# A change to a kernel

A Trainium2 kernel in raw Bass. Each change is traced through the code before it is run; then its result is given, and at the end why.

## The inputs

The reference program's inputs, by name, type and shape:

~~~text
x: float32 [8, 128, 128]
cond_8: float32 [8, 8]
L0_cond_W_base: float32 [128, 128]
L0_cond_b_base: float32 [128]
L0_cond_As: float32 [8, 16, 128]
L0_cond_Bs: float32 [8, 128, 16]
L0_ffn_router_w: float32 [8, 128]
L0_ffn_w1: float32 [8, 512, 128]
L0_ffn_b1: float32 [8, 512]
L0_ffn_w2: float32 [8, 128, 512]
L0_ffn_b2: float32 [8, 128]
L1_cond_W_up: float32 [8, 256, 128]
L1_cond_b_up: float32 [8, 256]
L1_cond_W_gate: float32 [8, 256, 128]
L1_cond_b_gate: float32 [8, 256]
L1_cond_W_down: float32 [8, 128, 256]
L1_cond_b_down: float32 [8, 128]
L1_ffn_Wg: float32 [128, 8]
L1_ffn_W1: float32 [8, 128, 512]
L1_ffn_b1: float32 [8, 512]
L1_ffn_W2: float32 [8, 512, 128]
L1_ffn_b2: float32 [8, 128]
~~~

## The kernel

This version passes the check below. Parts that the changes do not touch are left out, as marked.

~~~python
from contextlib import ExitStack
import numpy as np
import concourse.bass as bass
from concourse import mybir
P = 128
T, C = 1024, 128
NC = T // P
E = 8
R = 16
F = 512
NF = F // P
FW = F + NF
H = 256
# ... lines 14 to 27 stand in the diff
DIGITS = [float(NJ) ** -(s + 1) for s in range(6)] + [2.0 ** -25]
STEPS = len(DIGITS)
NEG = -3.0e38
F32 = mybir.dt.float32
BF16 = mybir.dt.bfloat16
I32 = mybir.dt.int32
I16 = mybir.dt.int16
U32 = mybir.dt.uint32
# ... lines 36 to 43 stand in the diff
    _n += _w
CONSTS = _n
BO, RT, CR, WB, LA, BB = 0, P, P + E, P + 2 * E, 2 * P + 2 * E, 3 * P + 2 * E
FIRST = BB + 1
B2R, C2R, CNR = 0, E * C, 2 * E * C
ROWS = CNR + NC * E
WU, WG, WD, BU, BG, BD = 0, H, 2 * H, 3 * H, 3 * H + 2, 3 * H + 4
CW = 3 * H + 5
def constants():
    t = np.zeros((P, CONSTS), np.float32)
    p = np.arange(P)
    def put(name, v):
        a, b = _AT[name]
        t[:, a:b] = v
    put("ident", np.eye(P))
    put("tri", p[:, None] < p[None, :])
# ... lines 60 to 70 stand in the diff
    return t
def adaln_moe(nc, xT, x, first, second, rows, w1, w2, cond_w, gate_w, v1, c1, v2, consts, out):
    with ExitStack() as ctx:
        def sb(name, shape, dt=F32):
            return ctx.enter_context(nc.sbuf_tensor(name, shape, dt))
        def sem(name):
            return ctx.enter_context(nc.semaphore(name))
        rows0 = nc.dram_tensor("rows0", (T, C), F32).ap()
        rows1 = nc.dram_tensor("rows1", (T, ROW), F32).ap()
        picked = nc.dram_tensor("picked", (K * T, C), F32).ap()
        plane = [nc.dram_tensor(f"plane{e}", (T, C), F32).ap() for e in range(PLANES)]
        bank = [ctx.enter_context(nc.psum_tensor(f"bank{i}", [P, 512], F32)) for i in range(8)]
        xT_sb = sb("xT_sb", [P, T])
# ... lines 84 to 90 left out
        bb_sb = first_sb[:, BB:BB + 1]
        b_sb = sb("b_sb", [P, C])
        w1_sb = sb("w1_sb", [P, E * FW])
        w2_sb = sb("w2_sb", [P, E * NF * C])
        b2_sb = sb("b2_sb", [P, E * C])
        cw_sb = sb("cw_sb", [P, NC, CW])
        gw_sb = sb("gw_sb", [P, P])
        v1_sb = sb("v1_sb", [P, E, F])
        c1_sb = sb("c1_sb", [P, E * NF])
# ... lines 100 to 114 stand in the diff
        m1s = sb("m1s", [P, NC, E])
        gmat = sb("gmat", [P, 2, NC, E])
        bsc = sb("bsc", [P, T])
        w_eff = sb("w_eff", [P, T])
        c_tok = sb("c_tok", [P, NC, C])
        lg = sb("lg", [P, NC, E])
        lg2 = sb("lg2", [P, NC, E])
        eq = sb("eq", [P, NC, E])
        top = sb("top", [P, K, NC])
# ... lines 124 to 152 stand in the diff
        dif2 = sb("dif2", [P, NC])
        scrap = sb("scrap", [P, 1])
        wt = sb("wt", [P, K, NC])
# ... lines 156 to 165 stand in the diff
        cols1 = xT_sb[:].bitcast(BF16).rearrange("p (s i) -> p s i", i=K * NC)
        zero = y0[:, 0:NC].rearrange("p c d -> p (c d)")
        iota_t = y0[:, NC:2 * NC].rearrange("p c d -> p (c d)")
        spread1h = [w2_sb[:, 2 * T:3 * T], w2_sb[:, 3 * T:4 * T],
                    y0[:, 2 * NC:3 * NC].rearrange("p c d -> p (c d)"), hT[:].rearrange("p r f -> p (r f)")]
        idx1f = sb("idx1f", [P, (E - PLANES) * NH])
        part = [(w1_sb, w2_sb)[e // 4][:, T * (e % 4):T * (e % 4) + T] for e in range(PLANES)]
# ... lines 173 to 175 left out
        cexp = sb("cexp", [1, NC], I32)
# ... lines 177 to 184 left out
        reached = bsc[:].bitcast(BF16)[:, 0:T]
# ... lines 186 to 195 left out
        half = sb("half", [P, NC * E], I16)
        loc1 = sb("loc1", [P, E, NC], I16)
        one1 = slot1h[:].rearrange("p s i -> p (s i)").rearrange("p (r s c) -> p r s c", r=2, c=NC)
        hlf1h = sb("hlf1h", [P, NC * E, NH], BF16)
# ... lines 200 to 212 stand in the diff
        cr2_ready, m1_ready, m1s_ready, g_ready, gmat_ready, logits = (sem(n) for n in (
            "cr2_ready", "m1_ready", "m1s_ready", "g_ready", "gmat_ready", "logits"))
        bsc_ready, w_summed, w_eff_ready, cols_ready = (sem(n) for n in (
            "bsc_ready", "w_summed", "w_eff_ready", "cols_ready"))
        hlf1h_ready, hlfv_ready = sem("hlf1h_ready"), [sem("hlfv_ready_0"), sem("hlfv_ready_1")]
# ... lines 218 to 225 stand in the diff
                             "y_ready", "y_kept", "scattered", "xa_ready"))
        PIECES = [(0, 1), (1, 4), (4, NC)]
        got_in = [sem(f"got_in_{h}") for h in range(len(PIECES))]
        x1_ready, x1_turned, x1T_ready, upgate, silu_ready, hid_ready, down, dT_ready = (sem(n) for n in (
            "x1_ready", "x1_turned", "x1T_ready", "upgate", "silu_ready", "hid_ready", "down", "dT_ready"))
        d_turned, row_ready, logits1, tanh_ready, scT_ready, s_turned, sc_ready, rows1_written = (sem(n) for n in (
            "d_turned", "row_ready", "logits1", "tanh_ready", "scT_ready", "s_turned", "sc_ready", "rows1_written"))
        enough_ready, counted, tau_ready, tau_spread, gteq_ready, prefix1, onehot1, slots1, idx1_ready = (sem(n) for n in (
            "enough_ready", "counted", "tau_ready", "tau_spread", "gteq_ready", "prefix1", "onehot1", "slots1", "idx1_ready"))
        gathered1 = [sem(f"gathered1_{e}") for e in range(E)]
        added = [sem(f"added_{e}") for e in range(E)]
        xg_turned, xgT_ready, h1_ready, h1T_ready, y1_ready, y1_kept, y1_sent = (sem(n) for n in (
            "xg_turned", "xgT_ready", "h1_ready", "h1T_ready", "y1_ready", "y1_kept", "y1_sent"))
        zero_ready, zeroed, out_ready, out_done = sem("zero_ready"), sem("zeroed"), sem("out_ready"), sem("out_done")
        part_in = [sem(f"part_in_{e}") for e in range(PLANES)]
# ... lines 241 to 258 stand in the diff
            def load(dst, src, s):
                sp.dma_start(dst, src).then_inc(s, 16)
            load(first_sb[:], first, in_first)
# ... lines 262 to 268 stand in the diff
            for g in range(2):
                sp.wait_ge(c_tok_ready, g + 1)
# ... lines 271 to 283 stand in the diff
                sp.wait_ge(x_turned, 2 * e + 2)
# ... lines 285 to 293 stand in the diff
            sp.wait_ge(x1_ready, NC)
            sp.wait_ge(zero_ready, 1)
            for e in range(PLANES):
                load(plane[e].rearrange("(p r) d -> p (r d)", p=P), zero, zeroed)
            sp.wait_ge(row_ready, NC)
            sp.wait_ge(sc_ready, 2)
            load(rows1.rearrange("(c p) d -> p c d", p=P), row[:], rows1_written)
            for e in range(PLANES):
                sp.wait_ge(added[e], 16 * NH)
                load(part[e].rearrange("p (c d) -> p c d", d=C), plane[e].rearrange("(c p) d -> p c d", p=P), part_in[e])
            for g in range(2):
                sp.wait_ge(out_ready, g + 1)
                load(out.rearrange("(c p) d -> p c d", p=P)[:, 4 * g:4 * g + 4], x1[:, 4 * g:4 * g + 4], out_done)
# ... lines 307 to 319 stand in the diff
                return bass.IndirectOffsetOnAxis(ap=idx[:, i:i + 1].bitcast(U32), axis=0)
            def gather(b):
                if b >= RING:
                    pool.wait_ge(x_turned, b - RING + 1)
# ... lines 324 to 361 stand in the diff
                      allow_small_or_imprecise_dtypes=True).then_inc(iota_ready, 1)
            def gather1(e):
                pool.wait_ge(idx1_ready, e + 1)
                for h in range(NH):
                    i = e * NH + h
                    pool.indirect_dma_start(out=xg[:, i], out_offset=None, in_=rows1,
                                            in_offset=rows_at(idx1, i)).then_inc(gathered1[e], 16)
            def add(e):
                for h in range(NH):
                    pool.wait_ge(y1_kept, NH * e + h + 1)
                    i = e * NH + h
                    pool.indirect_dma_start(out=plane[e], out_offset=rows_at(idx1, i), in_=y1[:, e % 2, h],
                                            in_offset=None).then_inc(added[e], 16)
            pool.wait_ge(hlf1h_ready, 1)
            pool.tensor_tensor(hlfv[:, :, :, 1], hlf1h[:].rearrange("p (c e) h -> p c e h", e=E),
                               const("cval").unsqueeze(2).unsqueeze(3).to_broadcast([P, NC, E, NH]), ALU.mult).then_inc(hlfv_ready[1], 1)
# ... lines 378 to 381 left out
            for e in range(PLANES):
                add(e)
# ... lines 384 to 386 left out
        def _(pe):
            ident = const("ident")
            def keep_warm(out_bank, n):
                for _ in range(n):
                    pe.matmul(out_bank[:], ones[:], ones[:].unsqueeze(1).to_broadcast([P, 4, P]), start=True, stop=True)
            pe.wait_ge(consts_ready, 1)
            keep_warm(bank[7], 6)
            pe.wait_ge(in_first, 16)
            pe.matmul(bank[0][:, 0:E], bT_sb, rt_sb, start=True, stop=True).then_inc(m1_ready, 1)
            keep_warm(bank[7], 1)
            rt_all = rt_sb.unsqueeze(1).to_broadcast([P, NC, E])
# ... lines 398 to 400 left out
            pe.matmul(bank[1][:, NC * E:2 * NC * E], bb_sb.to_broadcast([P, P]), rt_all, start=True, stop=True).then_inc(g_ready, 1)
            keep_warm(bank[7], 3)
            pe.wait_ge(in_xT, 16)
            pe.wait_ge(gmat_ready, 1)
            for c in range(NC):
                mm = pe.matmul(bank[4][:, E * c:E * c + E], xT_sb[:, P * c:P * c + P], gmat[:, 0, c], start=True, stop=True)
            mm.then_inc(logits, 1)
            pe.wait_ge(in_const, 16)
            for g in range(2):
                pe.matmul(bank[2 + g][:], wb_sb, ident.unsqueeze(1).to_broadcast([P, 4, P]), start=True, stop=False)
# ... lines 411 to 413 left out
            def project(g):
                pe.wait_ge(w_eff_ready, g + 1)
                for c in range(4 * g, 4 * g + 4):
# ... lines 417 to 478 stand in the diff
                pe.wait_ge(x1_ready, b + 1)
                if b >= 1:
                    pe.wait_ge(x1T_ready, b)
                pe.transpose(bank[0][:, 0:P], x1[:, b], ident).then_inc(x1_turned, 1)
            def up_gate(b):
# ... lines 484 to 486 left out
                for m in range(4):
                    mm = pe.matmul(bank[2 + b % 2][:, P * m:P * m + P], cw_sb[:, b, P * m:P * m + P], x1T[:, b % 2],
                                   start=True, stop=True)
                mm.then_inc(upgate, 1)
            def down1(b):
# ... lines 492 to 494 left out
                for h in range(2):
                    mm = pe.matmul(bank[4 + b % 2][:, 0:P], cw_sb[:, b, WD + P * h:WD + P * h + P],
                                   hid[:, b % 2, h], start=(h == 0), stop=(h == 1))
                mm.then_inc(down, 1)
            def turn_d(b):
# ... lines 500 to 502 left out
                pe.transpose(bank[6][:, 0:P], dT[:, P * b:P * b + P], ident).then_inc(d_turned, 1)
                mm = pe.matmul(bank[(7, 1)[b // 4]][:, P * (b % 4):P * (b % 4) + P], gw_sb[:], dT[:, P * b:P * b + P],
                               start=True, stop=True)
                if b % 4 == 3:
                    mm.then_inc(logits1, 1)
            pe.wait_ge(in_gw, 32)
# ... lines 509 to 517 left out
            for c in range(NC):
                if c % 4 == 0:
                    pe.wait_ge(scT_ready, c // 4 + 1)
                mm = pe.transpose(bank[2 + c // 4][:, P * (c % 4):P * (c % 4) + P], scT[:, P * c:P * c + P], ident)
                if c % 4 == 3:
                    mm.then_inc(s_turned, 1)
            for s in range(STEPS):
                pe.wait_ge(enough_ready, s + 1)
                pe.matmul(bank[4][:, 0:1], same[:], enough[:], start=True, stop=True).then_inc(counted, 1)
            pe.wait_ge(tau_ready, 1)
            pe.transpose(bank[5][:, 0:P], tau[:].to_broadcast([P, P]), ident).then_inc(tau_spread, 1)
# ... lines 529 to 535 left out
            pe.matmul(bank[3][:, 0:NC * E], tri[:], gteq[:, 1], start=False, stop=True).then_inc(prefix1, 1)
            def find_slots(e):
# ... lines 538 to 540 left out
                for c in range(NC):
                    mm = pe.matmul(bank[1][:, 0:2 * NH], one1[:, e % 2, :, c],
                                   hlfv[:, c, e].rearrange("p v h -> p (v h)"), start=(c == 0), stop=(c == NC - 1))
                mm.then_inc(slots1, 1)
            def turn_xg(e):
# ... lines 546 to 548 left out
                for h in range(NH):
                    mm = pe.transpose(bank[0][:, P * h:P * h + P], xg[:, e * NH + h, 0:C], ident)
                mm.then_inc(xg_turned, 1)
            def up1(e, h):
# ... lines 553 to 556 left out
                for f in range(2):
                    fc = 2 * h + f
                    mm = pe.matmul(bank[2 + u % 3][:, CAP * f:CAP * f + CAP], v1_sb[:, e, P * fc:P * fc + P],
                                   xgT[:, e % 2], start=True, stop=True)
                mm.then_inc(h1_ready, 1)
            def down_e(e):
                pe.wait_ge(h1T_ready, 4 * (e + 1))
                for h in range(NH):
                    if e >= 1:
                        pe.wait_ge(y1_ready, NH * (e - 1) + h + 1)
                    for f in range(NF):
                        mm = pe.matmul(bank[6 + h][:, 0:C], h1T[:, e % 2, f, P * h:P * h + P],
                                       v2_sb[:, e, f], start=(f == 0), stop=(f == NF - 1))
                    mm.then_inc(y1_sent, 1)
            def spread_out(e):
                for h in range(NH):
# ... lines 573 to 575 left out
                    for c in range(NC):
                        mm = pe.matmul(bank[(1, 5)[c // 4]][:, P * (c % 4):P * (c % 4) + P], spread1h[n][:, P * c:P * c + P],
                                       y1[:, e % 2, h], start=(n == 0 and c % 4 == 0), stop=(n == (E - PLANES) * NH - 1 and c % 4 == 3))
                        if n == (E - PLANES) * NH - 1 and c % 4 == 3:
                            mm.then_inc(summed, 1)
            pe.wait_ge(in_v, 16 * 2 * E)
# ... lines 582 to 610 left out
        def _(act):
            act.wait_ge(in_second, 16)
            act.wait_ge(cr2_ready, 1)
            for c in range(NC):
                act.activation(bsc[:, C * c:C * c + C], b_sb[:], ACT.Identity, scale=cr2[:, c:c + 1]).then_inc(bsc_ready, 1)
            act.wait_ge(in_const, 16)
            act.activation(cols0, const("iota").unsqueeze(2).to_broadcast([P, P, K * NC]), ACT.Copy).then_inc(cols_ready, 1)
# ... lines 618 to 623 left out
            act.wait_ge(blk1h_ready, 1)
            act.activation(blkv[:, :, 0], blk1h[:], ACT.Identity, scale=const("pcol")).then_inc(blkv_ready[0], 1)
            act.wait_ge(shift_ready, 1)
            act.activation(expd[:], shifted[:], ACT.Exp).then_inc(exp_ready, 1)
# ... lines 628 to 649 stand in the diff
                    act.wait_ge(upgate, b - 1)
                act.activation(x1T[:, b % 2], bank[0][:, 0:P], ACT.Copy).then_inc(x1T_ready, 1)
            def silu(b):
# ... lines 653 to 655 left out
                for h in range(2):
                    ins = act.activation(su[:, b % 2, h], bank[2 + b % 2][:, P * h:P * h + P], ACT.Silu,
                                         bias=cw_sb[:, b, BU + h:BU + h + 1])
                ins.then_inc(silu_ready, 1)
            def take_d(b):
                act.wait_ge(down, b + 1)
                act.activation(dT[:, P * b:P * b + P], bank[4 + b % 2][:, 0:P], ACT.Identity,
                               bias=cw_sb[:, b, BD:BD + 1]).then_inc(dT_ready, 1)
# ... lines 664 to 688 left out
            act.activation(hlfv[:, :, :, 0].rearrange("p c e h -> p (c e) h"), hlf1h[:], ACT.Identity,
                           scale=const("pcol")).then_inc(hlfv_ready[0], 1)
# ... lines 691 to 695 left out
            def gelu(e, h):
# ... lines 697 to 699 left out
                for f in range(2):
                    fc = 2 * h + f
                    act.activation(h1T[:, e % 2, fc], bank[2 + (2 * e + h) % 3][:, CAP * f:CAP * f + CAP],
                                   ACT.Gelu, bias=c1_sb[:, e * NF + fc:e * NF + fc + 1]).then_inc(h1T_ready, 1)
# ... lines 704 to 716 left out
        def _(v):
            done = [0]
            def link(ins):
                done[0] = done[0] + 1
                ins.then_inc(dve, 1)
                v.wait_ge(dve, done[0])
            def bc(ap, dim, n):
                return ap.unsqueeze(dim).to_broadcast([*ap.shape[:dim], n, *ap.shape[dim:]])
            def int_sum(out_ap, in_ap):
                with nc.allow_low_precision(reason="integers, exact in float32"):
                    return v.tensor_reduce(out_ap, in_ap, AX.X, ALU.add)
            v.memset(ones[:], 1.0).then_inc(consts_ready, 1)
            v.wait_ge(in_first, 16)
            v.tensor_scalar(cr2[:], cr_sb, LORA_SCALE, None, ALU.mult).then_inc(cr2_ready, 1)
            v.wait_ge(cr2_ready, 1)
            v.wait_ge(m1_ready, 1)
            v.tensor_tensor(m1s[:], bc(bank[0][:, 0:E], 1, NC), bc(cr2[:], 2, E), ALU.mult).then_inc(m1s_ready, 1)
            v.wait_ge(g_ready, 1)
            v.tensor_copy(gmat[:].rearrange("p v b e -> p (v b e)"), bank[1][:, 0:2 * NC * E]).then_inc(gmat_ready, 1)
            v.wait_ge(in_const, 16)
            v.tensor_copy(tri[:], const("tri"))
# ... lines 738 to 743 stand in the diff
                                 gmat[:, 1].rearrange("p c e -> p (c e)"), ALU.add))
            for k in range(K):
                src = (lg, lg2)[k]
                link(v.tensor_reduce(top[:, k], src[:], AX.X, ALU.max))
                link(v.tensor_tensor(eq[:], src[:], bc(top[:, k], 2, E), ALU.is_equal))
                link(v.tensor_tensor(eq[:], eq[:], bc(const("rev"), 1, NC), ALU.mult))
                link(v.tensor_reduce(mr[:], eq[:], AX.X, ALU.max))
                link(v.tensor_tensor(sel[:, k], eq[:], bc(mr[:], 2, E), ALU.is_equal))
# ... lines 752 to 806 stand in the diff
            link(v.tensor_scalar(den2[:], den2[:], 1.0, None, ALU.add))
            link(v.reciprocal(wt[:, 0], den2[:]))
            link(v.tensor_tensor(wt[:, 1], wt[:, 0], den[:], ALU.mult))
            v.wait_ge(in_x, 16)
            def add_first(c):
# ... lines 812 to 814 left out
                v.scalar_tensor_tensor(xa[:, c], got[:, 0, c], wt[:, 0, c:c + 1], x_sb[:, c], ALU.mult, ALU.add).then_inc(xa_ready, 1)
            def add_second(c):
                v.wait_ge(xa_ready, c + 1)
                v.scalar_tensor_tensor(x1[:, c], got[:, 1, c], wt[:, 1, c:c + 1], xa[:, c], ALU.mult, ALU.add).then_inc(x1_ready, 1)
            def gate_up(b):
# ... lines 820 to 822 left out
                for h in range(2):
                    ins = v.scalar_tensor_tensor(hid[:, b % 2, h], bank[2 + b % 2][:, P * (2 + h):P * (3 + h)],
                                                 cw_sb[:, b, BG + h:BG + h + 1], su[:, b % 2, h], ALU.add, ALU.mult)
                ins.then_inc(hid_ready, 1)
# ... lines 827 to 839 left out
            for g in range(2):
                v.wait_ge(tanh_ready, g + 1)
                v.tensor_scalar(scT[:, 512 * g:512 * g + 512], th[:, 512 * g:512 * g + 512], 1.0, 0.5, ALU.add,
                                ALU.mult).then_inc(scT_ready, 1)
            v.wait_ge(scT_ready, 2)
            steps = const("steps")
            for s in range(STEPS):
                now = thr[:] if s else steps[:, 0:1]
                link(v.tensor_scalar(reached, scT, now, None, ALU.is_ge, ALU.add, accum_out=count[:]))
                v.tensor_scalar(enough[:], count[:], float(CAP), None, ALU.is_ge).then_inc(enough_ready, 1)
# ... lines 850 to 855 left out
                ins = v.scalar_tensor_tensor(tau[:], bank[4][:, 0:1], DIGITS[s], tau[:], ALU.mult, ALU.add)
# ... lines 857 to 860 left out
            ins.then_inc(tau_ready, 1)
# ... lines 862 to 867 left out
            ins = v.tensor_tensor(at, sc[:], bc(tau_all, 1, NC), ALU.is_equal)
            ins.then_inc(gteq_ready, 1)
# ... lines 870 to 880 left out
            v.tensor_tensor(hlf1h[:], bc(iota[:, 0:NH], 1, NC * E), bc(half[:], 2, NH), ALU.is_equal).then_inc(hlf1h_ready, 1)
            def place(e):
                if e >= 2:
                    v.wait_ge(slots1, e - 1)
                v.tensor_tensor(one1[:, e % 2], cols1[:, :, 0:NC], bc(loc1[:, e], 1, P),
                                ALU.is_equal).then_inc(onehot1, 1)
# ... lines 887 to 890 left out
            def spread_rows():
# ... lines 892 to 894 left out
                for n in range((E - PLANES) * NH):
                    v.tensor_scalar(spread1h[n], iota_t, idx1f[:, n:n + 1], None, ALU.is_equal).then_inc(spread_ready, 1)
            def score(e, h):
# ... lines 898 to 900 left out
                v.tensor_tensor(yb[:, e % 2, h], bank[6 + h][:, 0:C], c2b_sb[:, e], ALU.add).then_inc(y1_ready, 1)
                v.wait_ge(y1_ready, NH * e + h + 1)
                v.tensor_scalar(y1[:, e % 2, h], yb[:, e % 2, h], xg[:, e * NH + h, C + e:C + e + 1], None,
                                ALU.mult).then_inc(y1_kept, 1)
            acc = x1[:].rearrange("p c d -> p (c d)")
# ... lines 906 to 911 stand in the diff
            place(E - 1)
            for e in range(E):
                for h in range(NH):
# ... lines 915 to 923 left out
            for g in range(2):
                v.wait_ge(summed, g + 1)
                v.tensor_tensor(acc[:, 512 * g:512 * g + 512], acc[:, 512 * g:512 * g + 512], bank[(1, 5)[g]][:],
                                ALU.add).then_inc(out_ready, 1)
def kernel(x, cond_8, L0_cond_W_base, L0_cond_b_base, L0_cond_As, L0_cond_Bs, L0_ffn_router_w, L0_ffn_w1,
# ... lines 929 to 932 left out
    a = np.asarray
    table = constants()
    xf = a(x).reshape(T, C)
    parts = (P, E, F // P, C)
# ... lines 937 to 940 left out
        a(L1_cond_b_down).reshape(E, P, 1)], axis=2)
# ... lines 942 to 972 left out
~~~

## The check

Each version is built for the chip and then run in the instruction-level simulator with its race detector on. The run must end, and the outputs must be finite and agree with the reference within bounds. A version can fail by a data race, a semaphore race, a deadlock, NaN or inf, wrong values, a read of memory that it has not written, or a refusal by the build. The simulator fills memory that was never written with NaN and refuses most reads of bytes that still belong to an earlier tile.

## Change 1, to the kernel above

~~~diff
--- before.py
+++ after.py
@@ -14,14 +14,10 @@
 K = 2
 LORA_SCALE = 32.0 / R
 RING = 4
-NB = K * T // P + E - 1
-MIN_BLOCKS = K * T // P
-MIN_GROUPS = MIN_BLOCKS // RING
-MAX_GROUPS = -(-NB // RING)
-NBP = MAX_GROUPS * RING
+NB = K * T // P
+NPAIR = NB + E - 1
 CAP = 256
 NH = CAP // P
-PAD = 4096
 ROW = C + E
 PLANES = 6
 NJ = P // E
@@ -36,8 +32,8 @@
 ALU = mybir.AluOpType
 ACT = mybir.ActivationFunctionType
 AX = mybir.AxisListType
-_WIDTHS = [("ident", P), ("tri", P), ("iota", P), ("rev", E), ("pcol", 1), ("blk0", E), ("lt", E * E),
-           ("dval", K * NC), ("cval", NC), ("same", P), ("steps", STEPS)]
+_WIDTHS = [("ident", P), ("tri", P), ("iota", P), ("rev", E), ("pcol", 1), ("lt", NC * E), ("le", E),
+           ("slotj", NPAIR), ("dval", K * NC), ("cval", NC), ("same", P), ("steps", STEPS)]
 _AT, _n = {}, 0
 for _name, _w in _WIDTHS:
     _AT[_name] = (_n, _n + _w)
@@ -60,11 +56,15 @@
     put("iota", p[None, :])
     put("rev", E - np.arange(E)[None, :])
     put("pcol", p[:, None])
-    put("blk0", P * np.arange(E)[None, :])
-    e = np.arange(E)
-    put("lt", (e[None, :] < e[:, None]).reshape(1, -1))
+    held = np.arange(NC * E) % E
+    _n = NC * E
+    a, b = _AT["lt"]
+    t[:_n, a:b] = held[:, None] < held[None, :]
+    a, b = _AT["le"]
+    t[:_n, a:b] = held[:, None] <= np.arange(E)[None, :]
+    put("slotj", P * np.arange(NPAIR)[None, :] + p[:, None])
     k, c = np.meshgrid(np.arange(K), np.arange(NC), indexing="ij")
-    put("dval", (P * c + T * k - PAD).reshape(1, -1))
+    put("dval", (P * c + T * k).reshape(1, -1))
     put("cval", P * np.arange(NC)[None, :])
     put("same", p[:, None] // NJ == p[None, :] // NJ)
     put("steps", (p[:, None] % NJ + 1) * np.array(DIGITS)[None, :])
@@ -100,15 +100,15 @@
         v2_sb = sb("v2_sb", [P, E, NF, C])
         c2b_sb = sb("c2b_sb", [P, E, C])
         cst = sb("cst", [P, CONSTS])
-        rows_in = v2_sb[0:1].rearrange("p e f c -> p (e f c)")[:, 0:ROWS]
-        b2_row = rows_in[:, B2R:B2R + E * C]
-        c2b_row = rows_in[:, C2R:C2R + E * C]
-        crow = rows_in[:, CNR:CNR + NC * E].rearrange("p (b e) -> p b e", e=E)
+        crow_sb = sb("crow_sb", [1, NC * E])
+        crow = crow_sb[:].rearrange("p (b e) -> p b e", e=E)
         def const(name):
             a, b = _AT[name]
             return cst[:, a:b]
         tri = sb("tri", [P, P], BF16)
         iota = sb("iota", [P, P], BF16)
+        ltle = sb("ltle", [P, NC * E + E], BF16)
+        held = sb("held", [P, 1], BF16)
         ones = sb("ones", [P, P], BF16)
         same = sb("same", [P, P], BF16)
         cr2 = sb("cr2", [P, NC])
@@ -124,29 +124,25 @@
         mr = sb("mr", [P, NC])
         sel = sb("sel", [P, K, NC, E])
         mask = sb("mask", [P, NC, E], BF16)
-        nbig = sb("nbig", [P, E, E])
-        nblk = sb("nblk", [P, E])
-        before = sb("before", [P, E, E])
-        cblk = sb("cblk", [P, E])
-        cinc = sb("cinc", [P, E])
-        base = sb("base", [P, E])
-        pos = sb("pos", [P, NC, E])
+        cl = sb("cl", [P, E], I32)
+        cb = sb("cb", [P, E], I32)
+        passed = sb("passed", [P, E])
+        pairc = sb("pairc", [P, NPAIR, E])
+        pairx = sb("pairx", [P, NPAIR])
+        pairs_ = sb("pairs_", [P, NPAIR])
+        paire = sb("paire", [P, NPAIR])
+        pairm = sb("pairm", [P, NPAIR])
+        exi = sb("exi", [1, NPAIR], I32)
         psel = sb("psel", [P, K, NC, E])
         posk = sb("posk", [P, K * NC], I16)
         blk = sb("blk", [P, K * NC], I16)
         loc = sb("loc", [P, K * NC], I16)
         slot1h = sb("slot1h", [P, P, K * NC], BF16)
-        blk1h = sb("blk1h", [P, K * NC, NBP], BF16)
-        blkv = sb("blkv", [P, K * NC, 2, NBP], BF16)
-        idxf = sb("idxf", [P, NBP])
-        sidx = sb("sidx", [P, NBP], I32)
-        gidx = sb("gidx", [P, NBP], I32)
-        bexp = sb("bexp", [1, NBP, E])
-        bexf = sb("bexf", [1, NBP])
-        bexi = sb("bexi", [1, NBP], I32)
-        nall = sb("nall", [1, 1], I32)
-        extra = sb("extra", [1, 1], I32)
-        more = sb("more", [1, 1], I32)
+        blk1h = sb("blk1h", [P, K * NC, NB], BF16)
+        blkv = sb("blkv", [P, K * NC, 2, NB], BF16)
+        idxf = sb("idxf", [P, NB])
+        sidx = sb("sidx", [P, NB], I32)
+        gidx = sb("gidx", [P, NB], I32)
         shifted = sb("shifted", [P, NC, E])
         expd = sb("expd", [P, NC, E])
         zsum = sb("zsum", [P, NC])
@@ -156,10 +152,10 @@
         den = sb("den", [P, NC])
         den2 = sb("den2", [P, NC])
         xs = sb("xs", [P, RING, C])
-        xsT = sb("xsT", [P, 2, P])
         w1_now = sb("w1_now", [P, 2, FW])
         hT = sb("hT", [P, 2, F])
-        y0 = sb("y0", [P, NBP, C])
+        y0 = sb("y0", [P, 3 * NC, C])
+        yt = sb("yt", [P, 2, C])
         got = sb("got", [P, K, NC, C])
         xa = bsc[:].rearrange("p (c d) -> p c d", c=NC)
         cols0 = y0[:, 0:NC].rearrange("p c d -> p (c d)").bitcast(BF16).rearrange("p (s i) -> p s i", i=K * NC)
@@ -200,13 +196,14 @@
         hlfv = sb("hlfv", [P, NC, E, 2, NH], BF16)
         idx1 = sb("idx1", [P, E * NH], I32)
         xg = sb("xg", [P, E * NH, ROW])
+        xsT = xg[:].rearrange("p i r -> p (i r)")[:, 0:NB * P]
         xgT = sb("xgT", [P, 2, CAP])
         h1T = sb("h1T", [P, 2, NF, CAP])
         yb = sb("yb", [P, 2, NH, C])
         y1 = sb("y1", [P, 2, NH, C])
         in_first, in_xT, in_const, in_second, in_w1, in_w2, in_x, in_cw = (sem(n) for n in (
             "in_first", "in_xT", "in_const", "in_second", "in_w1", "in_w2", "in_x", "in_cw"))
-        in_gw, in_v, in_rows, spread = sem("in_gw"), sem("in_v"), sem("in_rows"), sem("spread")
+        in_gw, in_v, in_crow, in_b2, in_c2b = sem("in_gw"), sem("in_v"), sem("in_crow"), sem("in_b2"), sem("in_c2b")
         dve = sem("dve_steps")
         consts_ready = sem("consts_ready")
         cexp_ready = sem("cexp_ready")
@@ -218,8 +215,10 @@
         blk1h_ready, blkv_ready = sem("blk1h_ready"), [sem("blkv_ready_0"), sem("blkv_ready_1")]
         projected, c_tok_ready, rows0_written = sem("projected"), sem("c_tok_ready"), sem("rows0_written")
         mask_ready, prefix, onehots, slots = (sem(n) for n in ("mask_ready", "prefix", "onehots", "slots"))
-        idx_ready, bexp_ready, shift_ready, exp_ready = (sem(n) for n in (
-            "idx_ready", "bexp_ready", "shift_ready", "exp_ready"))
+        idx_ready, exi_ready, shift_ready, exp_ready = (sem(n) for n in (
+            "idx_ready", "exi_ready", "shift_ready", "exp_ready"))
+        held_in, held_ready, sidx_ready, pairm_ready, y0_cleared, yt_ready = (sem(n) for n in (
+            "held_in", "held_ready", "sidx_ready", "pairm_ready", "y0_cleared", "yt_ready"))
         gathered = [sem(f"gathered_{q}") for q in range(RING)]
         x_turned, xsT_ready, w1_now_ready, h_ready, hT_ready, y_ready, y_kept, scattered, xa_ready = (
             sem(n) for n in ("x_turned", "xsT_ready", "w1_now_ready", "h_ready", "hT_ready",
@@ -241,18 +240,6 @@
         iota_ready, spread_ready, summed = sem("iota_ready"), sem("spread_ready"), sem("summed")
         AHEAD = 4
         GATHERS_AHEAD = 5
-        def run_blocks(eng, groups, stages):
-            def step(k, q, first, last=0):
-                for i, work in stages:
-                    if first >= i >= last:
-                        work(k - i, (q - i) % RING, first - i)
-            for k in range(RING):
-                step(k, k, k)
-            with eng.Fori(1, groups) as g:
-                for q in range(RING):
-                    step(RING * g + q, q, NBP)
-            for j in range(max(i for i, _ in stages)):
-                step(groups * RING + j, j, NBP, last=j + 1)
         block = ctx.enter_context(nc.Block())
         @block.sync
         def _(sp):
@@ -262,7 +249,7 @@
             load(xT_sb[:], xT, in_xT)
             load(cst[:], consts, in_const)
             load(b_sb[:], second, in_second)
-            load(rows_in, rows, in_rows)
+            load(crow_sb[:], rows[:, CNR:CNR + NC * E], in_crow)
             load(w1_sb[:], w1, in_w1)
             W2H = 6 * NF * C
             load(w2_sb[:, 0:W2H], w2[:, 0:W2H], in_w2)
@@ -271,13 +258,13 @@
                 load(rows0.rearrange("(c p) d -> p c d", p=P)[:, 4 * g:4 * g + 4], c_tok[:, 4 * g:4 * g + 4],
                      rows0_written)
             load(w2_sb[:, W2H:], w2[:, W2H:], in_w2)
+            load(b2_sb[:], rows[:, B2R:B2R + E * C].to_broadcast([P, E * C]), in_b2)
             def load_cond(b):
                 e = sp.value_load(cexp[0:1, b:b + 1], min_val=0, max_val=E - 1)
                 load(cw_sb[:, b], cond_w[bass.ds(e, 1)].rearrange("o p w -> (o p) w"), in_cw)
             load(gw_sb[:], gate_w, in_gw)
             load(c1_sb[:], c1, in_gw)
             sp.wait_ge(cexp_ready, 1)
-            sp.wait_ge(spread, 2)
             for e in range(E):
                 sp.wait_ge(x_turned, 2 * e + 1)
                 load_cond(e)
@@ -285,9 +272,8 @@
                 load(v1_sb[:, e], v1[:, e * F:(e + 1) * F], in_v)
                 load(v2_sb[:, e].rearrange("p f c -> p (f c)"), v2[:, e * NF * C:(e + 1) * NF * C], in_v)
             load(x_sb[:], x.rearrange("(c p) d -> p c d", p=P), in_x)
-            sp.wait_ge(bexp_ready, 1)
-            blocks = sp.value_load(extra[0:1, 0:1], min_val=0, max_val=NB - MIN_BLOCKS) + MIN_BLOCKS
-            sp.wait_ge(scattered, blocks * 16)
+            load(c2b_sb[:].rearrange("p e c -> p (e c)"), rows[:, C2R:C2R + E * C].to_broadcast([P, E * C]), in_c2b)
+            sp.wait_ge(scattered, NB * 16)
             for h, (c0, c1_) in enumerate(PIECES):
                 for k in range(K):
                     load(got[:, k, c0:c1_], picked.rearrange("(k c p) d -> k p c d", p=P, k=K)[k, :, c0:c1_], got_in[h])
@@ -307,13 +293,6 @@
             sp.wait_ge(out_done, 32)
         @block.gpsimd
         def _(pool):
-            pool.wait_ge(in_rows, 16)
-            pool.partition_broadcast(b2_sb[:], b2_row).then_inc(spread, 1)
-            pool.partition_broadcast(c2b_sb[:].rearrange("p e c -> p (e c)"), c2b_row).then_inc(spread, 1)
-            pool.wait_ge(in_const, 16)
-            pool.wait_ge(blk1h_ready, 1)
-            pool.tensor_tensor(blkv[:, :, 1], blk1h[:], const("dval").unsqueeze(2).to_broadcast([P, K * NC, NBP]),
-                               ALU.mult).then_inc(blkv_ready[1], 1)
             pool.wait_ge(idx_ready, 1)
             pool.wait_ge(rows0_written, 32)
             def rows_at(idx, i):
@@ -324,38 +303,18 @@
                 pool.indirect_dma_start(out=xs[:, b % RING], out_offset=None, in_=rows0,
                                         in_offset=rows_at(gidx, b)).then_inc(gathered[b % RING], 16)
             def scatter(b):
-                pool.wait_ge(y_kept, b + 1)
-                pool.indirect_dma_start(out=picked, out_offset=rows_at(sidx, b), in_=y0[:, b], in_offset=None,
-                                        bounds_check=K * T - 1, oob_is_err=False).then_inc(scattered, 16)
-            LAG = 6
-            def move_group(g):
-                for b in range(RING * g, RING * g + RING):
-                    gather(b)
-                    if b >= LAG:
-                        scatter(b - LAG)
-            def scatter_rest(b, end):
-                if b < end:
-                    with pool.If(blocks > b):
-                        scatter(b)
-                        scatter_rest(b + 1, end)
-            def move_rest(g):
-                def last():
-                    for b in range(RING * g - LAG, max(MIN_BLOCKS, RING * (g - 1) + 1)):
-                        scatter(b)
-                    scatter_rest(max(MIN_BLOCKS, RING * (g - 1) + 1), RING * g)
-                if g == MAX_GROUPS:
-                    last()
-                    return
-                with pool.If(blocks > RING * g):
-                    move_group(g)
-                    move_rest(g + 1)
-                with pool.Else():
-                    last()
-            for g in range(MIN_GROUPS):
-                move_group(g)
-            pool.wait_ge(bexp_ready, 1)
-            blocks = pool.value_load(extra[0:1, 0:1], min_val=0, max_val=NB - MIN_BLOCKS) + MIN_BLOCKS
-            move_rest(MIN_GROUPS)
+                pool.wait_ge(y_kept, min(b + E, NPAIR))
+                pool.indirect_dma_start(out=picked, out_offset=rows_at(sidx, b), in_=y0[:, b],
+                                        in_offset=None).then_inc(scattered, 16)
+            LAG = 13
+            for b in range(NB):
+                gather(b)
+                if b == LAG:
+                    pool.wait_ge(sidx_ready, 1)
+                if b >= LAG:
+                    scatter(b - LAG)
+            for b in range(NB - LAG, NB):
+                scatter(b)
             pool.wait_ge(got_in[0], 32)
             pool.memset(zero, 0.0).then_inc(zero_ready, 1)
             pool.iota(iota_t, [[1, T]], base=0, channel_multiplier=0,
@@ -417,62 +376,68 @@
                     mm = pe.matmul(bank[5 + g][:, P * (c % 4):P * (c % 4) + P], xT_sb[:, P * c:P * c + P],
                                    w_eff[:, P * c:P * c + P], start=True, stop=True)
                 mm.then_inc(projected, 1)
-            def running_counts(out_ap, m, width):
-                pe.matmul(out_ap[:, 0:width], tri[:], m[:, 0:width], start=True, stop=True)
+            def running_counts(out_ap, m, width, last=True):
+                pe.matmul(out_ap[:, 0:NC * width], tri[:], m[:, 0:NC * width], start=True, stop=False)
                 for d in range(1, NC):
                     pe.matmul(out_ap[:, d * width:NC * width], ones[:], m[:, 0:(NC - d) * width],
-                              start=(d == 1), stop=False)
-                pe.matmul(out_ap[:, width:NC * width], tri[:], m[:, width:NC * width], start=False, stop=True)
-            def totals(out_ap, m, width):
-                for c in range(NC):
-                    mm = pe.matmul(out_ap, ones[:], m[:, c * width:(c + 1) * width], start=(c == 0), stop=(c == NC - 1))
-                return mm
+                              start=False, stop=last and d == NC - 1)
             sum_weights(0)
             sum_weights(1)
             pe.wait_ge(mask_ready, 1)
             m0 = mask[:].rearrange("p c e -> p (c e)")
-            running_counts(bank[7][:, 0:NC * E], m0, E)
-            totals(bank[0][:, 0:E], m0, E).then_inc(prefix, 1)
+            pe.matmul(bank[0][0:NC * E, 0:1], m0, ones[:, 0:1], start=True, stop=True).then_inc(held_in, 1)
+            running_counts(bank[7][:, 0:NC * E], m0, E, last=False)
+            pe.wait_ge(held_ready, 1)
+            held_all = held[0:NC * E].to_broadcast([NC * E, P])
+            pe.matmul(bank[7][:, 0:NC * E], held_all, ltle[0:NC * E, 0:NC * E], start=False, stop=True)
+            pe.matmul(bank[0][:, 0:E], held_all, ltle[0:NC * E, NC * E:NC * E + E], start=True, stop=True).then_inc(prefix, 1)
             project(0)
             project(1)
-            keep_warm(bank[3], 8)
+            keep_warm(bank[3], 3)
             for blkv_part in blkv_ready:
                 pe.wait_ge(blkv_part, 1)
             pe.wait_ge(onehots, 1)
             for i in range(K * NC):
-                mm = pe.matmul(bank[1][:, 0:2 * NBP], slot1h[:, :, i], blkv[:, i].rearrange("p v b -> p (v b)"),
+                mm = pe.matmul(bank[1][:, 0:2 * NB], slot1h[:, :, i], blkv[:, i].rearrange("p v b -> p (v b)"),
                                start=(i == 0), stop=(i == K * NC - 1))
             mm.then_inc(slots, 1)
-            keep_warm(bank[0], 12)
-            pe.wait_ge(bexp_ready, 1)
-            groups = pe.value_load(more[0:1, 0:1], min_val=0, max_val=MAX_GROUPS - MIN_GROUPS) + MIN_GROUPS
-            pe.wait_ge(in_w2, 32)
-            def turn_x(k, q, n):
-                pe.wait_ge(gathered[q], (k - q) * (16 // RING) + 16)
-                if n >= 2:
-                    pe.wait_ge(xsT_ready, k - 1)
-                pe.transpose(bank[q % 2][:, 0:P], xs[:, q], ident).then_inc(x_turned, 1)
-            def up(k, q, n):
-                pe.wait_ge(w1_now_ready, k + 1)
-                pe.wait_ge(xsT_ready, k + 1)
-                if n >= 2:
-                    pe.wait_ge(hT_ready, k - 1)
+            keep_warm(bank[3], 9)
+            def turn_x(b):
+                pe.wait_ge(gathered[b % RING], 16 * (b // RING) + 16)
+                if b >= 2:
+                    pe.wait_ge(xsT_ready, b - 1)
+                pe.transpose(bank[b % 2][:, 0:P], xs[:, b % RING], ident).then_inc(x_turned, 1)
+            expert = {}
+            def up(j):
+                pe.wait_ge(w1_now_ready, j + 1)
+                pe.wait_ge(xsT_ready, min(j, NB - 1) + 1)
+                if j >= 2:
+                    pe.wait_ge(hT_ready, j - 1)
+                e = expert[j] = pe.value_load(exi[0:1, j:j + 1], min_val=max(0, j - NB + 1), max_val=min(j, E - 1))
                 for f in range(NF):
-                    mm = pe.matmul(bank[2 + q % 2][:, P * f:P * f + P], w1_now[:, q % 2, P * f:P * f + P], xsT[:, q % 2],
-                                   start=True, stop=True)
+                    mm = pe.matmul(bank[2 + j % 2][:, P * f:P * f + P], w1_now[:, j % 2, P * f:P * f + P],
+                                   xsT[:, bass.ds((j - e) * P, P)], start=True, stop=True)
                 mm.then_inc(h_ready, 1)
-            def down0(k, q, n):
-                e = pe.value_load(bexi[0:1, bass.ds(k, 1)], min_val=0, max_val=E - 1)
-                pe.wait_ge(hT_ready, k + 1)
-                if n >= 2:
-                    pe.wait_ge(y_kept, k - 1)
+            def down0(j):
+                e = expert[j]
+                pe.wait_ge(hT_ready, j + 1)
+                if j >= 2:
+                    pe.wait_ge(yt_ready, j - 1)
                 for f in range(NF):
-                    mm = pe.matmul(bank[6 + q % 2][:, 0:C], hT[:, q % 2, P * f:P * f + P],
+                    mm = pe.matmul(bank[6 + j % 2][:, 0:C], hT[:, j % 2, P * f:P * f + P],
                                    w2_sb[:, bass.ds(e * (NF * C) + f * C, C)], start=(f == 0), stop=(f == NF - 1))
                 mm.then_inc(y_ready, 1)
-            run_blocks(pe, groups, [(0, turn_x), (1, up), (2, down0)])
-            blocks = pe.value_load(extra[0:1, 0:1], min_val=0, max_val=NB - MIN_BLOCKS) + MIN_BLOCKS
-            pe.wait_ge(scattered, blocks * 16)
+            pe.wait_ge(exi_ready, 1)
+            for j in range(NPAIR + 2):
+                if j < NB:
+                    turn_x(j)
+                if 0 <= j - 1 < NPAIR:
+                    up(j - 1)
+                if j == 2:
+                    pe.wait_ge(in_w2, 32)
+                if 0 <= j - 2 < NPAIR:
+                    down0(j - 2)
+            pe.wait_ge(scattered, NB * 16)
             keep_warm(bank[0], 12)
             pe.wait_ge(in_cw, 16 * NC)
             def turn_x1(b):
@@ -628,22 +593,22 @@
             act.activation(den[:], dif2[:], ACT.Exp).then_inc(exp_ready, 1)
             act.activation(scrap[:], bb_sb, ACT.Silu)
             act.activation(cols1, const("iota").unsqueeze(2).to_broadcast([P, P, K * NC]), ACT.Copy).then_inc(cols_ready, 1)
-            def take_x(k, q, n):
-                act.wait_ge(x_turned, k + 1)
-                if n >= 2:
-                    act.wait_ge(h_ready, k - 1)
-                act.activation(xsT[:, q % 2], bank[q % 2][:, 0:P], ACT.Identity, bias=bb_sb).then_inc(xsT_ready, 1)
-            def take_h(k, q, n):
-                act.wait_ge(h_ready, k + 1)
-                if n >= 2:
-                    act.wait_ge(y_ready, k - 1)
+            def take_x(b):
+                act.wait_ge(x_turned, b + 1)
+                act.activation(xsT[:, P * b:P * b + P], bank[b % 2][:, 0:P], ACT.Identity, bias=bb_sb).then_inc(xsT_ready, 1)
+            def take_h(j):
+                act.wait_ge(h_ready, j + 1)
+                if j >= 2:
+                    act.wait_ge(y_ready, j - 1)
                 for f in range(NF):
-                    ins = act.activation(hT[:, q % 2, P * f:P * f + P], bank[2 + q % 2][:, P * f:P * f + P], ACT.Relu,
-                                         bias=w1_now[:, q % 2, F + f:F + f + 1])
+                    ins = act.activation(hT[:, j % 2, P * f:P * f + P], bank[2 + j % 2][:, P * f:P * f + P], ACT.Relu,
+                                         bias=w1_now[:, j % 2, F + f:F + f + 1])
                 ins.then_inc(hT_ready, 1)
-            act.wait_ge(bexp_ready, 1)
-            groups = act.value_load(more[0:1, 0:1], min_val=0, max_val=MAX_GROUPS - MIN_GROUPS) + MIN_GROUPS
-            run_blocks(act, groups, [(0, take_x), (1, take_h)])
+            for j in range(NPAIR + 1):
+                if j < NB:
+                    take_x(j)
+                if 0 <= j - 1 < NPAIR:
+                    take_h(j - 1)
             def take_x1(b):
                 act.wait_ge(x1_turned, b + 1)
                 if b >= 2:
@@ -738,6 +703,7 @@
             v.tensor_copy(same[:], const("same"))
             v.memset(tau[:], 0.0)
             v.tensor_copy(iota[:], const("iota"))
+            v.tensor_copy(ltle[:], cst[:, _AT["lt"][0]:_AT["le"][1]])
             v.wait_ge(gmat_ready, 1)
             v.wait_ge(logits, 1)
             link(v.tensor_tensor(lg[:].rearrange("p c e -> p (c e)"), bank[4][:, 0:NC * E],
@@ -752,55 +718,70 @@
                 if k == 0:
                     link(v.scalar_tensor_tensor(lg2[:], sel[:, 0], NEG, lg[:], ALU.mult, ALU.add))
             v.tensor_tensor(mask[:], sel[:, 0], sel[:, 1], ALU.add).then_inc(mask_ready, 1)
+            v.wait_ge(held_in, 1)
+            v.tensor_copy(held[0:NC * E], bank[0][0:NC * E, 0:1]).then_inc(held_ready, 1)
             v.tensor_tensor(dif2[:], top[:, 1], top[:, 0], ALU.subtract)
             v.tensor_tensor(shifted[:], lg[:], bc(top[:, 0], 2, E), ALU.subtract).then_inc(shift_ready, 1)
             v.wait_ge(prefix, 1)
-            link(v.tensor_tensor(nbig[:], bc(bank[0][:, 0:E], 2, E), bc(const("blk0"), 1, E), ALU.is_gt))
-            link(v.tensor_reduce(nblk[:], nbig[:], AX.X, ALU.add))
-            link(v.tensor_tensor(before[:], bc(nblk[:], 1, E), const("lt").rearrange("p (a b) -> p a b", b=E), ALU.mult))
-            link(v.tensor_reduce(cblk[:], before[:], AX.X, ALU.add))
-            link(v.tensor_scalar(base[:], cblk[:], float(P), None, ALU.mult))
-            link(v.tensor_tensor(pos[:], bank[7][:, 0:NC * E].rearrange("p (c e) -> p c e", e=E), bc(base[:], 1, NC), ALU.add))
-            for k in range(K):
-                v.tensor_tensor(psel[:, k], sel[:, k], pos[:], ALU.mult)
-            link(v.tensor_tensor(cinc[:], cblk[:], nblk[:], ALU.add))
+            pos = bank[7][:, 0:NC * E].rearrange("p (c e) -> p c e", e=E)
+            link(v.tensor_tensor(psel[:], sel[:], bc(pos, 1, K), ALU.mult))
             link(int_sum(posk[:], psel[:].rearrange("p k c e -> p (k c) e")))
             v.tensor_scalar(blk[:], posk[:], 7, None, ALU.logical_shift_right)
             link(v.tensor_scalar(loc[:], posk[:], P - 1, None, ALU.bitwise_and))
-            v.tensor_tensor(blk1h[:], bc(iota[:, 0:NBP], 1, K * NC), bc(blk[:], 2, NBP), ALU.is_equal).then_inc(blk1h_ready, 1)
+            v.tensor_tensor(blk1h[:], bc(iota[:, 0:NB], 1, K * NC), bc(blk[:], 2, NB), ALU.is_equal).then_inc(blk1h_ready, 1)
+            v.wait_ge(blk1h_ready, 1)
+            v.tensor_tensor(blkv[:, :, 1], blk1h[:], bc(const("dval"), 2, NB), ALU.mult).then_inc(blkv_ready[1], 1)
             v.wait_ge(cols_ready, 1)
             v.tensor_tensor(slot1h[:], cols0, bc(loc[:], 1, P), ALU.is_equal).then_inc(onehots, 1)
-            link(v.tensor_tensor(bexp[:], bc(cinc[0:1], 1, NBP), bc(iota[0:1, 0:NBP], 2, E), ALU.is_le))
-            v.tensor_reduce(bexf[:], bexp[:], AX.X, ALU.add)
-            v.tensor_scalar(nall[:], cinc[0:1, E - 1:E], float(RING - 1 - RING * MIN_GROUPS), None, ALU.add)
+            link(v.tensor_scalar(cl[:], bank[0][:, 0:E], float(K * T - 1), None, ALU.min))
+            link(v.tensor_scalar(cb[:], cl[:], 7, None, ALU.logical_shift_right))
+            link(v.tensor_tensor(passed[:], cb[:], const("iota")[:, 0:E], ALU.add))
+            link(v.tensor_tensor(pairc[:], bc(passed[:], 1, NPAIR), bc(const("iota")[:, 0:NPAIR], 2, E), ALU.is_lt))
+            link(v.tensor_reduce(pairx[:], pairc[:], AX.X, ALU.add))
+            v.tensor_copy(exi[:], pairx[0:1]).then_inc(exi_ready, 1)
             v.wait_ge(slots, 1)
-            link(v.tensor_reduce(idxf[:], bank[1][:, 0:2 * NBP].rearrange("p (v b) -> p b v", v=2), AX.X, ALU.add))
-            link(v.tensor_scalar(sidx[:], idxf[:], float(PAD), None, ALU.add))
+            link(v.tensor_reduce(idxf[:], bank[1][:, 0:2 * NB].rearrange("p (v b) -> p b v", v=2), AX.X, ALU.add))
+            v.tensor_copy(sidx[:], idxf[:]).then_inc(sidx_ready, 1)
+            v.wait_ge(sidx_ready, 1)
             v.tensor_scalar(gidx[:], sidx[:], T - 1, None, ALU.bitwise_and).then_inc(idx_ready, 1)
-            v.tensor_scalar(more[:], nall[:], 2, None, ALU.logical_shift_right)
-            v.tensor_scalar(extra[:], cinc[0:1, E - 1:E], float(-MIN_BLOCKS), None, ALU.add)
-            v.tensor_scalar(bexi[:], bexf[:], float(E - 1), None, ALU.min).then_inc(bexp_ready, 1)
-            v.wait_ge(in_rows, 16)
+            expert = {}
+            def take_w1(j):
+                e = expert[j] = v.value_load(exi[0:1, j:j + 1], min_val=max(0, j - NB + 1), max_val=min(j, E - 1))
+                if j >= 2:
+                    v.wait_ge(hT_ready, j - 1)
+                v.tensor_copy(w1_now[:, j % 2], w1_sb[:, bass.ds(e * FW, FW)]).then_inc(w1_now_ready, 1)
+            v.wait_ge(exi_ready, 1)
+            v.wait_ge(in_w1, 16)
+            take_w1(0)
+            take_w1(1)
+            v.memset(y0[:, 0:NB], 0.0).then_inc(y0_cleared, 1)
+            link(v.scalar_tensor_tensor(pairs_[:], pairx[:], float(-P), const("slotj"), ALU.mult, ALU.add))
+            link(v.tensor_tensor(pairc[:], bc(bank[0][:, 0:E], 1, NPAIR), bc(pairs_[:], 2, E), ALU.is_le))
+            link(v.tensor_reduce(paire[:], pairc[:], AX.X, ALU.add))
+            v.tensor_tensor(pairm[:], paire[:], pairx[:], ALU.is_equal).then_inc(pairm_ready, 1)
+            v.wait_ge(in_crow, 16)
             link(v.tensor_reduce(cmax[:], crow, AX.X, ALU.max))
             link(v.tensor_tensor(carg[:], crow, bc(cmax[:], 2, E), ALU.is_equal))
             link(v.tensor_tensor(carg[:], carg[:], bc(const("rev")[0:1], 1, NC), ALU.mult))
             link(v.tensor_reduce(cmax[:], carg[:], AX.X, ALU.max))
             v.tensor_scalar(cexp[:], cmax[:], -1.0, float(E), ALU.mult, ALU.add).then_inc(cexp_ready, 1)
-            v.wait_ge(spread, 2)
-            v.wait_ge(in_w1, 16)
-            def take_w1(k, q, n):
-                e = v.value_load(bexi[0:1, bass.ds(k, 1)], min_val=0, max_val=E - 1)
-                if n >= 2:
-                    v.wait_ge(hT_ready, k - 1)
-                v.tensor_copy(w1_now[:, q % 2], w1_sb[:, bass.ds(e * FW, FW)]).then_inc(w1_now_ready, 1)
-            def add_b2(k, q, n):
-                e = v.value_load(bexi[0:1, bass.ds(k, 1)], min_val=0, max_val=E - 1)
-                v.wait_ge(y_ready, k + 1)
-                v.tensor_tensor(y0[:, bass.ds(k, 1)].rearrange("p o c -> p (o c)"), bank[6 + q % 2][:, 0:C],
-                                b2_sb[:, bass.ds(e * C, C)], ALU.add).then_inc(y_kept, 1)
-            v.wait_ge(bexp_ready, 1)
-            groups = v.value_load(more[0:1, 0:1], min_val=0, max_val=MAX_GROUPS - MIN_GROUPS) + MIN_GROUPS
-            run_blocks(v, groups, [(0, take_w1), (2, add_b2)])
+            def keep(j):
+                e = expert[j]
+                v.wait_ge(y_ready, j + 1)
+                v.tensor_tensor(yt[:, j % 2], bank[6 + j % 2][:, 0:C], b2_sb[:, bass.ds(e * C, C)],
+                                ALU.add).then_inc(yt_ready, 1)
+                v.wait_ge(yt_ready, j + 1)
+                if j:
+                    v.wait_ge(y_kept, j)
+                at_b = y0[:, bass.ds(j - e, 1)].rearrange("p o c -> p (o c)")
+                v.scalar_tensor_tensor(at_b, yt[:, j % 2], pairm[:, j:j + 1], at_b, ALU.mult, ALU.add).then_inc(y_kept, 1)
+            v.wait_ge(in_b2, 16)
+            v.wait_ge(y0_cleared, 1)
+            v.wait_ge(pairm_ready, 1)
+            for j in range(2, NPAIR + 2):
+                if j < NPAIR:
+                    take_w1(j)
+                keep(j - 2)
             v.wait_ge(exp_ready, 2)
             link(v.tensor_reduce(zsum[:], expd[:], AX.X, ALU.add))
             link(v.scalar_tensor_tensor(den2[:], zsum[:], 1e-9, den[:], ALU.mult, ALU.add))
@@ -906,6 +887,7 @@
             def take_part(e):
                 v.wait_ge(part_in[e], 16)
                 link(v.tensor_tensor(acc, acc, part[e], ALU.add))
+            v.wait_ge(in_c2b, 16)
             for e in range(E - 1):
                 place(e)
                 index(e)
~~~

### Trace

1. Hunks in order.
 - Constants: NB = 16, NPAIR = 16+7 = 23; `PAD`, `NBP` and the group bounds go.
 - Table: `lt` (64 columns), `le` (8) and `slotj` (23) replace `blk0` and the old `lt`; `dval` loses `-PAD`.
 - Buffers: `crow_sb`, `ltle`, `held`; then `cl`, `cb`, `passed`, `pairc`, `pairx`, `pairs_`, `paire`, `pairm`, `exi`. `y0` has 24 blocks, `yt` is new, and `xsT` becomes a view of `xg`.
 - Semaphores: `in_crow`, `in_b2`, `in_c2b`, `exi_ready`, `held_in`, `held_ready`, `sidx_ready`, `pairm_ready`, `y0_cleared`, `yt_ready`; `run_blocks` goes.
 - SP: row loads become broadcast DMAs, and a fixed `scattered` total is awaited.
 - Pool: static gather and scatter, `LAG = 13`.
 - PE: `running_counts` in one group, `held` matmuls in banks 0 and 7, static `turn_x`/`up`/`down0`.
 - ACT: static `take_x`/`take_h`.
 - DVE: the `ltle` copy, new position arithmetic, `take_w1`, `keep`, and a late `in_c2b` wait.

2. Counting arithmetic. `pe.matmul(bank[0][0:NC * E, 0:1], m0, ones[:, 0:1], ...)` gives one count per (chunk, expert) on 64 partitions, at most 128, exact in bf16. `lt` sums rows whose expert is lower, giving the expert's start; `le` gives the inclusive running total C_e. `running_counts(..., last=False)` opens bank 7 with `start=True` over all 64 columns, and the rest add, including the `held_all` product. The Trainium skill's PSUM page says a write without the first flag adds where bits are set, so the sum is right: `pos` is a rank in a dense order 0..2047. Values close.

3. Pair arithmetic. `cl` = min(C_e, 2047), `cb` = cl >> 7, `passed` = cb + e, `pairx[j]` counts passed < j. For j = 0, x = 0. For j = 22, passed[7] = 15+7 = 22 is not below 22, so x = 7 and block j-x = 15. For a middle j = 10, x is at most 7 and at least 0, agreeing with `min_val=max(0, j - NB + 1)` and `max_val=min(j, E - 1)`. `pairs_` = 128(j-x)+p is the slot; `paire` counts C_e <= slot, which is that slot's expert; `pairm` keeps exactly one pair per slot. This closes as correct arithmetic, provided the operands are intact when read.

4. `held` and `ltle` before use. The copy to `ltle` precedes many `link` waits on DVE, then `held_ready`. PE waits `held_ready` before both uses. DVE's read of bank 0 for `held` finishes before PE rewrites bank 0 columns 0:8, again by `pe.wait_ge(held_ready, 1)`. Closed.

5. Who reads bank 0 after `prefix`? First read: `link(v.tensor_scalar(cl[:], bank[0][:, 0:E], ...))`, before `exi_ready`. Second read: `link(v.tensor_tensor(pairc[:], bc(bank[0][:, 0:E], 1, NPAIR), bc(pairs_[:], 2, E), ALU.is_le))`. On DVE this second read comes after `exi_ready`, after `idx_ready`, after `take_w1(0)`, `take_w1(1)` and the memset of `y0[:, 0:NB]`.

6. Who writes bank 0 next? PE runs `keep_warm(bank[3], 9)`, which is harmless, then `pe.wait_ge(exi_ready, 1)`, then `turn_x(0)`: `pe.wait_ge(gathered[b % RING], 16)` and `pe.transpose(bank[b % 2][:, 0:P], ...)` with b = 0, into bank 0 columns 0:128. These cover columns 0:8. Does any wait place the `pairc` read first? `exi_ready` is incremented before it. `gathered[0]` follows `gather(0)`, which needs `idx_ready` and `rows0_written`; `idx_ready` also comes before the read in DVE order. The guard `if b >= 2` does not apply at b = 0. `pairm_ready`, which does follow the read, is awaited only by DVE itself in the printed lines.

7. Could an indirect chain close it? `up(0)` waits `w1_now_ready` 1 and comes after `turn_x(0)` in the PE queue. `turn_x(2)` waits `xsT_ready` 1, and that depends on ACT, not on `pairc`. So the read and the transposes are unordered.

8. Is the window real? After `idx_ready`, DVE does two copies of 516 fp32 columns, a memset of 2048 elements at one cycle each (about 2.1 µs at 0.96 GHz), and a linked step before `pairc`. It also waits `in_w1`. The gather has about 1 µs to first byte and about 2 µs fixed cost. The two are close, so a transpose can land before or during the read. The PSUM page says two engines on one bank and quadrant together raise a collision, and a late read would see x rows in place of the running totals. The suspicion stands.

9. Remaining PSUM places. Bank 1 is read by `idxf` before `idx_ready`, so `turn_x(1)` is after it. Bank 7 is read by `psel`, linked before `exi_ready`, so `down0(1)` is after it. Banks 2/3: `up(j)` waits `hT_ready` j-1. Banks 6/7: `down0(j)` waits `yt_ready` j-1, and `keep` reads them before that increment. For `turn_x(b)`, `xsT_ready` b-1 covers the bank two trips back. These close.

10. SBUF and progress. `xsT` takes 2048 of `xg`'s 16·136 = 2176 columns. `cols0` lies in `y0` blocks 0 to 7; its reader `slot1h` completes through `onehots` and `slots` before the memset. `keep` waits `y0_cleared`, `pairm_ready` and `y_kept` j. Scatter b waits min(b+8, 23): block b's last pair is j = b+7, so 8 at b = 0 and 23 at b = 15. At b = 13 Pool needs `y_kept` 8, which gathers 0..12 feed; gather 14 needs `x_turned` 11. No cycle. `cw_sb` loads no longer wait `spread`, whose increments are gone with it. `b2_sb` is guarded by `in_b2`; `c2b_sb` by `in_c2b`.

11. Builder matters. `exi` loads give 23 values on PE and 23 on DVE; how many registers the builder keeps live cannot be settled from the code, so a refusal stays a small possibility. Operands: `held` broadcast as stationary is SBUF, DVE reads one PSUM input per instruction, and Pool no longer touches `blkv[:, :, 1]`. Whether the left-out lines 529 to 535 use `totals` is not visible.

12. Weighing. The unordered pair, DVE's `pairc` read of bank 0 against PE's `turn_x(0)` write, exists on every schedule, since no printed semaphore joins them. Wrong values would be only its consequence, and the race detector should meet it first. The forecast is a data race on PSUM bank 0.

Verdict before the run: it fails with a data race (chance of passing: 6 in 100).

### Result

The version failed with a data race.

~~~text
PsumBankConflict: PSUM bank conflict (core 0): DVE READ(bank0) and the earlier PE WRITE(bank0) both use PSUM bank 0, partitions 0-31, and nothing orders them: the earlier instruction is PE instruction #74 and engine DVE is only synchronized with PE instructions through #64.
Prior Instruction I-581 :  PE Matmult wait:S[gathered_0]>=16 out=[dt.float32@bank0_set:[[512, 128], [1, 128]]] in=[dt.float32@cst_set:[[647, 128], [1, 128]], dt.float32@xs_set:[[512, 128], [1, 128]]] start_tensor_calc=True stop_tensor_calc=True is_transpose=True tile_size=(128, 128) tile_position=(0, 0)  update:S[x_turned]++1
Current Instruction I-2841 : DVE TensorTensor wait:S[dve_steps]>=22 out=[dt.float32@pairc_set:[[184, 128], [1, 184]]] in=[dt.float32@bank0_set:[[512, 128], [0, 23], [1, 8]], dt.float32@pairs__set:[[23, 128], [1, 23], [0, 8]]] op=AluOpType.is_le  update:S[dve_steps]++1
~~~

## Trying a fix

Steps 5 and 6 found this. PE #74, I-581, waiting `gathered_0`>=16, is `turn_x(0)`; DVE I-2841 is the second `pairc` read. PE #64 is as far as DVE is synchronized. Copying the totals into the spent `passed` before `exi_ready` supplies the order without stalling PE.

~~~diff
--- before.py
+++ after.py
@@ -739,4 +739,5 @@
             link(v.tensor_tensor(pairc[:], bc(passed[:], 1, NPAIR), bc(const("iota")[:, 0:NPAIR], 2, E), ALU.is_lt))
             link(v.tensor_reduce(pairx[:], pairc[:], AX.X, ALU.add))
+            link(v.tensor_copy(passed[:], bank[0][:, 0:E]))
             v.tensor_copy(exi[:], pairx[0:1]).then_inc(exi_ready, 1)
             v.wait_ge(slots, 1)
@@ -757,5 +758,5 @@
             v.memset(y0[:, 0:NB], 0.0).then_inc(y0_cleared, 1)
             link(v.scalar_tensor_tensor(pairs_[:], pairx[:], float(-P), const("slotj"), ALU.mult, ALU.add))
-            link(v.tensor_tensor(pairc[:], bc(bank[0][:, 0:E], 1, NPAIR), bc(pairs_[:], 2, E), ALU.is_le))
+            link(v.tensor_tensor(pairc[:], bc(passed[:], 1, NPAIR), bc(pairs_[:], 2, E), ALU.is_le))
             link(v.tensor_reduce(paire[:], pairc[:], AX.X, ALU.add))
             v.tensor_tensor(pairm[:], paire[:], pairx[:], ALU.is_equal).then_inc(pairm_ready, 1)
~~~

The last DVE read of these totals in bank 0 now completes before `exi_ready`, which PE awaits before `turn_x(0)`. `passed` is float32 and already consumed by the first, linked `pairc`, so it holds the unclamped totals exactly and costs no SBUF. `link` counts the extra step itself. What remains is a second fault behind the first, perhaps in the new `y0` scatter or the `xg` view; the printed waits there close, so passing is likely. Chance of passing: 84 in 100.

The patched version passed the check.

The run confirms the cure: the late read of the totals is now from SBUF, so the overlap with the transposes is harmless. The patched version was not run on a chip. "without stalling PE" is too strong: the copy is one more linked step before `exi_ready`, which PE awaits; whether PE waits longer for it was not measured. A PE wait on `pairm_ready` before `turn_x(0)` was another place to mend.

## Why change 1 failed

The rule, from the message: two engines' uses of one PSUM bank in the same group of 32 partitions must be ordered. Before the change the totals were read once there, into `nbig`, linked before `onehots`, which PE awaited before it next wrote the bank.

On a chip, overlapping accesses can return wrong data by the Trainium skill's PSUM page, and a late read would take x values as running totals and corrupt `pairm`; whether that happens depends on timing (not run).

The trace in hindsight. The forecast was right; steps 5 and 6 decided it. Step 8's timing is a guess about the chip; in the simulated order the write came first. Step 11's register doubt is settled, since the build accepted the loads. Its note on lines 529 to 535 rested on left-out lines; the patched version passed with those lines unchanged.

To carry over. When a change adds a later read of a PSUM bank, check that at least one wait of the bank's next writer, directly or through a chain, is met only after that read, not merely after an earlier read of the same data.
